# A change to a kernel

A Trainium2 kernel in raw Bass. Each change is traced through the code before it is run; then its result is given, and at the end why.

## The inputs

From the reference program:

~~~python
kernel_name = 'mk_adaln_ffn_d2_seqx_r8_7a10b1'
~~~

The reference program's inputs, by name, type and shape:

~~~text
x: float32 [128, 32, 128]
cond_8: float32 [128, 8]
L0_cond_W_base: float32 [128, 128]
L0_cond_b_base: float32 [128]
L0_cond_As: float32 [8, 16, 128]
L0_cond_Bs: float32 [8, 128, 16]
L0_ffn_weight: float32 [128, 128]
L0_ffn_gamma: float32 [128]
L0_ffn_beta: float32 [128]
L1_cond_skill_gate: float32 [8, 128, 512]
L1_cond_skill_up: float32 [8, 128, 512]
L1_cond_skill_down: float32 [8, 512, 128]
L1_cond_shared_gate: float32 [128, 512]
L1_cond_shared_up: float32 [128, 512]
L1_cond_shared_down: float32 [512, 128]
L1_ffn_w_gate: float32 [384, 128]
L1_ffn_w_up: float32 [384, 128]
L1_ffn_w_down: float32 [128, 384]
~~~

## The kernel

This version passes the check below. Parts that the changes do not touch are left out, as marked.

~~~python
from contextlib import ExitStack
import concourse.bass as bass
from concourse import mybir
F32 = mybir.dt.float32
F32R = mybir.dt.float32r
BF16 = mybir.dt.bfloat16
I32 = mybir.dt.int32
I16 = mybir.dt.int16
U16 = mybir.dt.uint16
U32 = mybir.dt.uint32
ALU = mybir.AluOpType
ACT = mybir.ActivationFunctionType
X = mybir.AxisListType.X
ADD, SUB, MUL = ALU.add, ALU.subtract, ALU.mult
RMAX = bass.bass_isa.ReduceOp.max
T = 32
E = 8
NT = 70
NSLOT = 288
CH = 18
RM = 12582912.0
EARLY = 3
class Queue:
    def __init__(self, sem):
        self.sem, self.n, self.items = sem, 0, []
    def do(self, fn, *waits, sig=True):
        self.n += bool(sig)
        self.items.append((waits, fn, self.sem if sig else None, 1))
        return (self.sem, self.n)
    def dma(self, fn, sem, count, *waits):
        self.items.append((waits, fn, sem, 16))
        return (sem, 16 * count)
    def wait(self, *waits):
        self.items.append((waits, None, None, 0))
    def emit(self, eng):
        seen = {}
        for waits, fn, sem, by in self.items:
            for s, v in waits:
                if v > seen.get(s.name, 0):
                    eng.wait_ge(s, v)
                    seen[s.name] = v
            if fn is not None:
                ins = fn(eng)
                if sem is not None:
                    ins.then_inc(sem, by)
def program(nc, x, cond, Wb, bb, As, Bs, fw, gamma, beta, sg, su, sd, hg, hu, hd, wg, wu, wd, out):
    ctx = ExitStack()
    with ctx:
        base = 16512
        off = [base]
        def at(name, shape, dt, o=None):
            n = 2 if dt in (BF16, I16, U16) else 4
            for d in shape[1:]:
                n *= d
            n = (n + 31) // 32 * 32
            if o is None:
                o = off[0]
                off[0] += n
            assert o + n <= 229344, (name, o + n)
            return nc.alloc_sbuf_tensor_at(name, shape, dt, offset=o)
        def sem(name):
            return ctx.enter_context(nc.semaphore(name))
        ps = ctx.enter_context(nc.psum_tensor("ps", [128, 4096], F32))
        bank = [ps[:, 512 * i:512 * i + 512] for i in range(8)]
        X1h = at("X1h", [128, T, 128], F32R)
        X1l = at("X1l", [128, T, 128], F32R)
        identF = at("identF", [128, 128], F32)
        identR = at("identR", [128, 128], F32R)
        WQ = at("WQ", [128, 9, 128], F32)
        Pm = at("Pm", [128, NSLOT], F32R)
        S = at("S", [128, 192], F32)
        S4 = at("S4", [128, 48], F32)
        etI = at("etI", [1, 72], I32)
        sidx = at("sidx", [128, 8], U32)
        R1 = off[0]
        WMh = [at(f"WMh{m}", [128, E * 512], F32R) for m in range(2)]
        WMl = [at(f"WMl{m}", [128, E * 512], F32R) for m in range(2)]
        WD = at("WD", [128, 2, E * 512], F32R)
        RB = off[0]
# ... lines 80 to 96 left out
        tern = at("tern", [128, 128], BF16)
        qT = at("qT", [128, T * 128], BF16, RB + 32768)
        o = RB + 16384
        wbr = at("wbr", [128, 128], F32, o)
        asr = at("asr", [128, 128], F32, o + 512)
# ... lines 102 to 111 left out
        tmpP = at("tmpP", [128, NSLOT], F32, o + 4224)
        ioi = at("ioi", [128, NSLOT], I32, o + 5376)
        etF = at("etF", [1, 72], F32, o + 6528)
        ST = at("ST", [128, 2, 52], F32, o + 7168)
        o = RB
        XW = CH * 128
        xg = [[at("xgh0", [128, XW], F32R, o + 40960), at("xgh1", [128, XW], F32R, o)],
# ... lines 119 to 125 left out
        SHh = [at(f"SHh{m}", [128, 512], F32R, o + 59392 + 2048 * m) for m in range(2)]
        SHl = [at(f"SHl{m}", [128, 512], F32R, o + 63488 + 2048 * m) for m in range(2)]
        SD = at("SD", [128, 2, 512], F32R, o + 67584)
        C = at("C", [128, T, 128], F32, R1)
        G0 = at("G0", [128, T, 128], F32, R1 + 16384)
        G1 = at("G1", [128, T, 128], F32, R1 + 32768)
        HSh = at("HSh", [128, 2, 4, 512], F32R, R1 + 49152)
        HSl = at("HSl", [128, 2, 4, 512], F32R, R1 + 65536)
        HbS = at("HbS", [128, 4, 512], F32, R1 + 81920)
        XCh = at("XCh", [128, 4096], F32R, R1 + 16384)
        XCl = at("XCl", [128, 4096], F32R, R1 + 32768)
        U = at("U", [128, 3, 4096], F32, R1 + 49152)
        G = at("G", [128, 3, 4096], F32, RB)
        WFh = at("WFh", [128, 6, 128], F32R, RB + 49152)
        WFl = at("WFl", [128, 6, 128], F32R, RB + 52224)
        WFd = at("WFd", [128, 3, 2, 128], F32R, RB + 55296)
        ob = at("ob", [128, 4, 512], F32, RB + 58368)
        tS = at("tS", [128, 4, 1024], F32, R1)
        C_i = at("C_i", [128, 4096], I16, RB + 40960)
        U_i = at("U_i", [128, 3 * 4096], I16, R1 + 49152)
        G_i = at("G_i", [128, 3 * 4096], I16, R1 + 16384)
        t_i = at("t_i", [128, 4, 1024], U16, R1 + 40960)
        UF = at("UF", [128, 6, 1024], F32, R1 + 73728)
        O_i = at("O_i", [128, 3, 4096], I16, R1 + 49152)
        Oh = at("Oh", [128, 3, 4096], F32R, RB)
        Ol = at("Ol", [128, 3, 4096], F32R, R1)
        yscr = nc.dram_tensor("yscr", (4 * NT, 4096), F32, kind="Internal").ap()
        pe, act, dve, pool, sp = (Queue(sem(n)) for n in ("s_pe", "s_act", "s_dve", "s_pool", "s_sp"))
        def tr(o_, i_, id_):
            return lambda e: e.transpose(o_, i_, id_)
        def mm(o_, l, r, start, stop):
            return lambda e: e.matmul(o_, l, r, start=start, stop=stop, skip_group_check=True)
        def cp(o_, i_):
            return lambda e: e.tensor_copy(o_, i_)
        def acp(o_, i_, func=ACT.Copy, **kw):
            return lambda e: e.activation(o_, i_, func, **kw)
        def tt(o_, a, b, op):
            return lambda e: e.tensor_tensor(o_, a, b, op)
        def ts(o_, a, s1, s2, op0, op1=ALU.bypass):
            return lambda e: e.tensor_scalar(o_, a, s1, s2, op0, op1)
        def stt(o_, a, s, b, op0, op1):
            return lambda e: e.scalar_tensor_tensor(out=o_, in0=a, scalar=s, in1=b, op0=op0, op1=op1)
        def red(o_, i_, op, absv=False):
            return lambda e: e.tensor_reduce(o_, i_, X, op, apply_absolute_value=absv)
        def split(src, hi, lo, *waits, free=()):
            a = act.do(acp(hi, src), *waits, *free)
            return a, dve.do(tt(lo, src, hi.bitcast(F32), SUB), a, *waits, *free)
        s_in = [sem(f"s_in{i}") for i in range(8)]
        s_stg = [sem(f"s_stg{i}") for i in range(4)]
        l_x, l_stg, stg_free = [], {}, {}
        def load_w(n):
            e_, m, b = n // 3, n % 3, n % 4
            src = (sg, su, sd)[m][e_]
            dst = stg[:, b, :]
            if m == 2:
                src, dst = src.rearrange("(c p) h -> p c h", p=128), dst.rearrange("p (c h) -> p c h", c=4)
            l_stg[n] = sp.dma(lambda e: e.dma_start(dst, src), s_stg[b], n // 4 + 1, *opt(stg_free, n - 4))
        def opt(d, k):
            return (d[k],) if k in d else ()
        l_cond = act.dma(lambda e: e.dma_start(S[:, 0:8], cond), s_in[0], 1)
        act.dma(lambda e: e.dma_start(asr[:, :], As.rearrange("e r c -> (e r) c")), s_in[1], 1)
        act.dma(lambda e: e.dma_start(bsr[:, :].rearrange("o (e r) -> o e r", e=E), Bs.rearrange("e o r -> o e r")), s_in[1], 2)
        l_w0 = act.dma(lambda e: e.dma_start(wbr[:, :], Wb), s_in[1], 3)
        def load_x(j):
            k = sem(f"s_x{j}")
            l_x.append(sp.dma(lambda e, j=j: e.dma_start(xin[:, 8 * j:8 * j + 8, :], x[:, 8 * j:8 * j + 8, :]), k, 1))
        load_x(0)
        load_w(0)
        load_w(1)
        load_x(1)
        sp.dma(lambda e: e.dma_start(fwr[:, :], fw), s_in[2], 1)
        sp.dma(lambda e: e.dma_start(S[:, 143:144], bb.rearrange("(n a) -> n a", a=1)), s_in[2], 2)
        load_x(2)
        sp.dma(lambda e: e.dma_start(S[:, 8:9], gamma.rearrange("(n a) -> n a", a=1)), s_in[2], 3)
        l_fw = sp.dma(lambda e: e.dma_start(S[:, 9:10], beta.rearrange("(n a) -> n a", a=1)), s_in[2], 4)
        load_x(3)
        load_w(2)
        load_w(3)
        pool.do(lambda e: e.memset(identF[:, :], 0.0))
        pool.do(lambda e: e.memset(ones[:, :], 1.0))
        k_io8 = pool.do(lambda e: e.iota(ioi[:, :], pattern=[[1, NSLOT]], base=0, channel_multiplier=0))
        k0 = pool.do(lambda e: e.memset(tri[:, :], 1.0))
        k_id = pool.do(lambda e: e.affine_select(out=identF[:, :], in_=identF[:, :], compare_op=ALU.not_equal, fill=1.0,
                                                 base=0, pattern=[[-1, 128]], channel_multiplier=1), k0)
        k_tri = pool.do(lambda e: e.affine_select(out=tri[:, :], in_=tri[:, :], compare_op=ALU.is_gt, fill=0.0,
                                                  base=0, pattern=[[1, 128]], channel_multiplier=-1), k0)
        nw = 0
        def split_w(count):
            nonlocal nw
            for n in range(nw, min(nw + count, 3 * E)):
                e_, m, b = n // 3, n % 3, n % 4
                ws = slice(512 * e_, 512 * e_ + 512)
                hi, lo = ((WMh[m][:, ws], WMl[m][:, ws]) if m < 2 else (WD[:, 0, ws], WD[:, 1, ws]))
                if n % 3 == 2 and n > 4:
                    a = pool.do(ts(hi, stg[:, b, :], 1.0, 0.0, MUL, ADD), l_stg[n])
                else:
                    a = act.do(acp(hi, stg[:, b, :]), l_stg[n])
                stg_free[n] = pool.do(tt(lo, stg[:, b, :], hi.bitcast(F32), SUB), a)
                if n + 4 < 3 * E:
                    load_w(n + 4)
# ... lines 226 to 314 left out
        def fill(k=1):
            for _ in range(k):
                next(routing, None)
        d_rm = dve.do(lambda e: e.memset(S4[:, 36:37], RM))
        RMC = S4[:, 36:37]
# ... lines 320 to 323 left out
        p_ = pe.do(tr(bank[7][:, 256:384], bsr[:, :], identF[:, :]))
        d_ws, a_ws = None, {}
        small = ((WbTh, WbTl), (AsTh, AsTl), (BTh, BTl))
        for i, (h_, l_) in enumerate(small):
            a_ws[i] = act.do(acp(h_[:, :], bank[7][:, 128 * i:128 * i + 128]), p_)
        fill(1)
        for i, (h_, l_) in enumerate(small):
# ... lines 331 to 334 left out
        def root(v, a):
            d_ = dve.do(lambda e: e.reciprocal(v[:, 36:40], v[:, 44:48]), a)
            yield
            d_ = dve.do(tt(v[:, 28:32], v[:, 36:40], v[:, 36:40], MUL), d_)
            yield
            d_ = dve.do(tt(v[:, 28:32], v[:, 28:32], v[:, 40:44], MUL), d_)
            yield
            d_ = dve.do(ts(v[:, 28:32], v[:, 28:32], -0.5, 1.5, MUL, ADD), d_)
            yield
            d_ = dve.do(tt(v[:, 44:48], v[:, 28:32], v[:, 36:40], MUL), d_)
            yield
            tok["st"] = dve.do(stt(v[:, 48:52], v[:, 24:28], -0.5, v[:, 44:48], MUL, MUL), d_)
        none = iter(())
        for n in range(13):
# ... lines 349 to 364 left out
            if 0 <= j < 8:
                a_zs[j] = act.do(acp(zs[:, :], AZ, ACT.Identity, bias=S[:, 143:144]), p_z[j], l_fw, *opt(p_n, j - 1))
                Z = A2[j % 2]
# ... lines 368 to 443 left out
        d_ = dve.do(red(S[:, 180:181], S[:, 184:192], ALU.max), d_red[7])
        def allmax(src, dst, d_):
            return pool.do(lambda e: e.partition_all_reduce(dst, src, 128, RMAX), d_)
        k_ = allmax(S[:, 180:181], S[:, 181:182], d_)
        d_ = dve.do(ts(S[:, 182:183], S[:, 181:182], 1e-8, 1.0 / 127, ALU.max, MUL), k_)
# ... lines 449 to 455 left out
        def quant(j):
            c = slice(512 * j, 512 * j + 512)
            a_q[j] = act.do(acp(xnT[:, c], xnT[:, c], ACT.Identity, scale=S[:, 183:184], bias=RMC), d_sa, d_rm)
            d_qt[j] = dve.do(ts(qT[:, c], xnT[:, c], RM, None, SUB), a_q[j], *lastA)
        def product(j):
            c = slice(512 * j, 512 * j + 512)
            for t in range(4):
                p_ = pe.do(mm(bank[j % 4][:, 128 * t:128 * t + 128], qT[:, c][:, 128 * t:128 * t + 128], tern[:, :],
                              True, True), d_qt[j], *opt(d_q, j - 4), sig=(t == 3))
            p_q[j] = p_
        def add_x(j):
            xj = xin[:, 4 * j:4 * j + 4, :].rearrange("p t c -> p (t c)")
            xh = X1h[:, 4 * j:4 * j + 4, :].rearrange("p t c -> p (t c)")
            xl = X1l[:, 4 * j:4 * j + 4, :].rearrange("p t c -> p (t c)")
            d_q[j] = dve.do(stt(xj, bank[j % 4], S[:, 180:181], xj, MUL, ADD), p_q[j])
            x_h[j] = act.do(acp(xh, xj), d_q[j])
            x_l[j] = pool.do(tt(xl, xj, xh.bitcast(F32), SUB), x_h[j])
        def early(j, part):
            nonlocal bx
            k = 4 + bx % 4
# ... lines 476 to 486 left out
        def expert_of(i):
            def ld(e):
                reg[i] = e.value_load(etI[0:1, i:i + 1], min_val=0, max_val=7 * 512)
            pe.items.append(((d_et,), ld, None, 0))
# ... lines 491 to 517 left out
            def wide(c):
                return c.rearrange("p (q a) -> p q a", a=1).broadcast_to([128, 36, 32])
# ... lines 520 to 530 left out
        BG, BU, BT, BY, BX = (bank[0], bank[1]), (bank[2], bank[3]), (bank[4], bank[5]), bank[6], bank[7]
# ... lines 532 to 576 left out
        def turn(i):
            b = i % 2
            for q in range(4):
                p_ = pe.do(tr(BT[b][:, 128 * q:128 * q + 128], Hb[:, b, 128 * q:128 * q + 128], identF[:, :]),
                           d_h[i], *fT[b], sig=(q == 3))
            fH[b] = (p_,)
            a = act.do(acp(HTh[:, b, :], BT[b]), p_, *fHT[b])
            s_ht[i] = dve.do(tt(HTl[:, b, :], BT[b], HTh[:, b, :].bitcast(F32), SUB), a)
            fT[b] = (s_ht[i],)
# ... lines 586 to 620 left out
        for i in range(NT + 2):
# ... lines 622 to 632 left out
            if nxt[1] < 4:
                if units[nxt]:
                    gather(nxt)
            elif i < NT:
                for j in range(4):
                    if units[("s", j)]:
# ... lines 639 to 643 left out
        l_g = None
        for k, D in enumerate((G0, G1)):
            l_g = pool.dma(lambda e, k=k, D=D: e.indirect_dma_start(
                out=D[:, :, :].rearrange("p t c -> p (t c)"), out_offset=None, in_=yscr[:, :],
                in_offset=bass.IndirectOffsetOnAxis(ap=sidx[:, k:k + 1], axis=0)), s_g, k + 1)
        fHS = [(), ()]
        h_lo, d_y, k_g, d_k = {}, {}, {}, {}
        d_c = []
        def shared_hidden(n):
            d_hb[n] = dve.do(tt(HbS[:, n % 4, :], Gb[:, n % 2, :], BU[n % 2], MUL), p_up[n], a_up[n], *opt(h_lo, n - 4), *moe_done)
            fU[n % 2] = (d_hb[n],)
        def shared_split(n):
            j, q = n // 4, n % 4
            a = act.do(acp(HSh[:, j % 2, q, :], HbS[:, n % 4, :]), d_hb[n], *fHS[j % 2], *moe_done)
            h_lo[n] = (dve if n < 5 or n > 29 else pool).do(tt(HSl[:, j % 2, q, :], HbS[:, n % 4, :], HSh[:, j % 2, q, :].bitcast(F32), SUB), a)
        def flat(A, j, a=0, b=4):
            return A[:, 4 * j + a:4 * j + b, :].rearrange("p t c -> p (t c)")
        def weigh(j):
            k_g[j] = pool.do(ts(flat(G0, j), flat(G0, j), S[:, 38:39], 0.0, MUL, ADD), l_g, d_w01)
            d_k[j] = dve.do(stt(flat(G0, j), flat(G1, j), S[:, 39:40], flat(G0, j), MUL, ADD), k_g[j])
        def shared_down(m):
            j, q = m // 4, m % 4
            B, ws = (BY, BT[0])[j % 2], slice(128 * (m % 4), 128 * (m % 4) + 128)
            hi, lo = HSh[:, j % 2, q, :], HSl[:, j % 2, q, :]
            pe.do(mm(B, SD[:, 0, ws], hi, q == 0, False), h_lo[m], *fYS[j % 2], sig=False)
            pe.do(mm(B, SD[:, 1, ws], hi, False, False), sig=False)
            p_ = pe.do(mm(B, SD[:, 0, ws], lo, False, q == 3), sig=(q == 3))
            if q == 3:
                fHS[j % 2] = (p_,)
                if j < EARLY:
                    d_y[j] = act.do(acp(flat(C, j), B), p_)
                else:
                    d_y[j] = dve.do(tt(flat(C, j), B, flat(C, j), ADD), p_, a_k[j])
                fYS[j % 2] = (d_y[j],)
        def turn_k(j):
            nonlocal fK
            for t in range(4):
                p_ = pe.do(tr(BT[1][:, 128 * t:128 * t + 128], G0[:, 4 * j + t, :], identF[:, :]), d_k[j], *fK, sig=(t == 3))
            if j < EARLY:
                d_y[j] = dve.do(tt(flat(C, j), BT[1], flat(C, j), ADD), p_, d_y[j])
                fK = (d_y[j],)
            else:
                a_k[j] = act.do(acp(flat(C, j), BT[1]), p_)
                fK = (a_k[j],)
        def largest_c(j):
            d_c.append(dve.do(red(S[:, 184 + j:185 + j], flat(C, j), ALU.max, True), d_y[j]))
        fK, a_k = moe_done, {}
        fYS = [(*fY, moe_done[1]), (*fY, moe_done[1])]
        def turn_wf(g_):
            nonlocal d_wf
            for q in range(3):
                p_ = pe.do(tr(BX[:, 128 * q:128 * q + 128], WQ[:, 3 * g_ + q, :], identF[:, :]), *fX, *opt(a_wf, g_ - 1),
                           *((d_wf,) if d_wf else ()), tok["wq"], *opt(d_hb, 15), sig=(q == 2))
            if g_ < 2:
                h_ = WFh[:, 3 * g_:3 * g_ + 3, :].rearrange("p k c -> p (k c)")
                l_ = WFl[:, 3 * g_:3 * g_ + 3, :].rearrange("p k c -> p (k c)")
            else:
                h_, l_ = WFd[:, :, 0, :], WFd[:, :, 1, :]
            src = BX[:, 0:384] if g_ < 2 else BX[:, 0:384].rearrange("p (k c) -> p k c", k=3)
            a_wf[g_], d_wf = split(src, h_, l_, p_)
        a_wf, d_wf = {}, None
        turns = {11: 0, 13: 1, 15: 2, 16: 3, 20: 4, 24: 5, 28: 6, 30: 7}
        largest = {13: 0, 15: 1, 16: 2, 18: 3, 22: 4, 26: 5, 30: 6}
        for n in range(34):
# ... lines 708 to 715 left out
            if n in turns:
                turn_k(turns[n])
            if n < 16 and units[("s", 4 + n // 4)]:
                gather(("s", 4 + n // 4))
            if n in (18, 20, 22):
                turn_wf((n - 18) // 2)
            if n % 2 and 9 <= n < 25:
                weigh((n - 9) // 2)
            if n in largest:
                largest_c(largest[n])
        largest_c(7)
        end2 = [(pe.sem, pe.n), (act.sem, act.n), (dve.sem, dve.n), (pool.sem, pool.n)]
        act.do(acp(S[:, 11:12], S[:, 13:14], ACT.Sigmoid))
        MX, SX, IX, SU, IU, SG_, IG, SGQ, S2, I2, S3, I3, _, _, _, SXQ, SGR = range(48, 65)
        def col(k):
            return S[:, k:k + 1]
        d_ = dve.do(red(S[:, 60:61], S[:, 184:192], ALU.max), *d_c)
        k_ = allmax(S[:, 60:61], col(MX), d_)
        d_ = dve.do(ts(col(SX), col(MX), 1.0 / 32767, 1e-12, MUL, ALU.max), k_)
        d_ix = dve.do(lambda e: e.reciprocal(col(IX), col(SX)), d_)
        d_sxq = dve.do(ts(col(SXQ), col(SX), 1.0 / 32767, None, MUL), d_)
        d_xc = {}
        def quant_c(j):
            cs = slice(512 * j, 512 * j + 512)
            a = act.do(acp(C_i[:, cs], flat(C, j), ACT.Identity, scale=col(IX)), d_ix, *end2)
            if j % 2:
                k_ = pool.do(ts(flat(C, j), C_i[:, cs], 1.0, 0.0, MUL, ADD), a)
                a = act.do(acp(XCh[:, cs], C_i[:, cs]), a)
                d_xc[j] = pool.do(tt(XCl[:, cs], flat(C, j), XCh[:, cs].bitcast(F32), SUB), a, k_, *end2)
            else:
                a = pool.do(ts(XCh[:, cs], C_i[:, cs], 1.0, 0.0, MUL, ADD), a, *end2) if j else act.do(acp(XCh[:, cs], C_i[:, cs]), a)
                d_xc[j] = dve.do(tt(XCl[:, cs], C_i[:, cs], XCh[:, cs].bitcast(F32), SUB), a, *end2)
        bi = 0
        fb = {k: tuple(end2) for k in range(8)}
        dred = []
        def up_gate(w_, j):
            nonlocal bi
            D, m = (U, G)[w_], 64 + 24 * w_ + 3 * j
            cs = slice(512 * j, 512 * j + 512)
            for q in range(3):
                k = bi % 8
                B = bank[k]
                wh, wl = WFh[:, 3 * w_ + q, :], WFl[:, 3 * w_ + q, :]
                pe.do(mm(B, wh, XCh[:, cs], True, False), d_xc[j], d_wf, *fb[k], sig=False)
                pe.do(mm(B, wl, XCh[:, cs], False, False), sig=False)
                p_ = pe.do(mm(B, wh, XCl[:, cs], False, True))
                a = act.do(acp(D[:, q, cs], B), p_, *end2)
                fb[k] = (a,)
                dred.append(dve.do(red(S[:, m + q:m + q + 1], D[:, q, cs], ALU.max, True), a))
                bi += 1
        def scale_of(w_):
            k1 = 61 + w_
            d_ = dve.do(red(col(k1), S[:, 64 + 24 * w_:88 + 24 * w_], ALU.max), dred[-1])
            k_ = allmax(col(k1), col(MX), d_)
            sc, iv = (SU, IU) if w_ == 0 else (SG_, IG)
            d_ = dve.do(ts(col(sc), col(MX), col(SXQ), 1e-12, MUL, ALU.max), k_, d_sxq)
            d_ = dve.do(lambda e, iv=iv, sc=sc: e.reciprocal(col(iv), col(sc)), d_)
            return dve.do(tt(col(iv), col(iv), col(SX), MUL), d_)
        order = ((0, 0), (0, 1), (0, 2), (1, 0), (0, 3), (0, 4), (1, 1), (0, 5), (1, 2), (0, 6), (1, 3), (0, 7),
                 (1, 4), (1, 5), (1, 6), (1, 7))
        quant_c(0)
        quant_c(1)
        for w_, j in order:
            if w_ == 0 and j + 2 < 8:
                quant_c(j + 2)
            up_gate(w_, j)
            if (w_, j) == (0, 7):
                d_su = scale_of(0)
        endu = (pe.sem, pe.n)
        Uf = U[:, :, :].rearrange("p k n -> p (k n)")
        Gf = G[:, :, :].rearrange("p k n -> p (k n)")
        edge = (0, 256, 768, *range(1536, 11777, 1024), 12288)
        NP = len(edge) - 1
        def pc(p):
            return slice(edge[p], edge[p + 1])
        def part(A, k, p):
            return A[:, k, 0:edge[p + 1] - edge[p]]
        ON_POOL = (2, 4, 6, 8, 10)
        PIECES = (0, 1, 3, 2, 5, 4, 7, 6, 9, 8, 11, 10, 12, 13)
        THEN = {0: (0,), 1: (1,), 3: (3,), 5: (5, 2), 7: (7, 4), 9: (9, 6), 11: (11, 8), 12: (12,), 13: (10, 13)}
        k_f = {}
        k_u = {}
        def whole_u(p):
            k_u[p] = pool.do(ts(U_i[:, pc(p)], Uf[:, pc(p)], col(IU), 0.0, MUL, ADD), d_su, *opt(k_u, p - 1))
        for p in range(7):
            whole_u(p)
        d_s = scale_of(1)
        a_g, a_s, k_t, d_y2, g3 = {}, {}, {}, {}, {}
        d_sgq = dve.do(ts(col(SGQ), col(SG_), 1.0 / 65536, None, MUL), d_s)
        d_sgq = dve.do(ts(col(SGR), col(SGQ), 1.0 / 32767, None, MUL), d_sgq)
        for n in range(NP + 1):
            if n < NP:
                a_g[n] = act.do(acp(G_i[:, pc(n)], Gf[:, pc(n)], ACT.Identity, scale=col(IG)), d_s, endu)
            p = n - 1
            if 0 <= p < NP:
                a_s[p] = act.do(acp(part(tS, p % 4, p), G_i[:, pc(p)], ACT.Sigmoid, scale=col(SG_)), a_g[p], endu, *opt(k_t, p - 4))
                k_t[p] = pool.do(ts(part(t_i, p % 4, p), part(tS, p % 4, p), 65536.0, 0.0, MUL, ADD), a_s[p], *opt(d_y2, p - 4))
                d_y2[p] = dve.do(tt(Gf[:, pc(p)], G_i[:, pc(p)], part(t_i, p % 4, p), MUL), k_t[p], a_g[p])
                k = p + 5
                if 7 <= k < NP:
                    whole_u(k)
                elif NP <= k < NP + len(ON_POOL):
                    r_ = ON_POOL[k - NP]
                    k_f[r_] = pool.do(ts(part(UF, k - NP, r_), U_i[:, pc(r_)], 1.0, 0.0, MUL, ADD), k_u[NP - 1])
                if p:
                    g3[p - 1] = dve.do(red(S[:, 65 + p:66 + p], Gf[:, pc(p - 1)], ALU.max, True), d_y2[p - 1])
        g3[NP - 1] = dve.do(red(S[:, 65 + NP:66 + NP], Gf[:, pc(NP - 1)], ALU.max, True), d_y2[NP - 1])
        d_ = dve.do(red(col(61), S[:, 66:66 + NP], ALU.max), g3[NP - 1])
        k_ = allmax(col(61), col(MX), d_)
        d_s2 = dve.do(ts(col(S2), col(MX), col(SGR), 1e-12, MUL, ALU.max), k_, d_sgq)
        d_ = dve.do(lambda e: e.reciprocal(col(I2), col(S2)), d_s2)
        d_s = dve.do(tt(col(I2), col(I2), col(SGQ), MUL), d_)
        d_i3 = dve.do(tt(col(I3), col(S2), col(SU), MUL), d_s2)
        d_i3 = dve.do(ts(col(SGR), col(I3), 1.0 / 32767, None, MUL), d_i3)
        o = {}
        for p in PIECES:
            a = act.do(acp(G_i[:, pc(p)], Gf[:, pc(p)], ACT.Identity, scale=col(I2)), d_s)
            if p in ON_POOL:
                a = act.do(acp(Gf[:, pc(p)], G_i[:, pc(p)]), a)
                o[p] = pool.do(tt(Gf[:, pc(p)], Gf[:, pc(p)], part(UF, ON_POOL.index(p), p), MUL), a, k_f[p])
            else:
                o[p] = dve.do(tt(Gf[:, pc(p)], G_i[:, pc(p)], U_i[:, pc(p)], MUL), a, k_u[NP - 1])
            for r_ in THEN.get(p, ()):
                d_ = dve.do(red(S[:, 66 + r_:67 + r_], Gf[:, pc(r_)], ALU.max, True), d_, o[r_])
        d_ = dve.do(red(col(61), S[:, 66:66 + NP], ALU.max), d_)
        k_x, l_o = {}, {}
        def whole(j):
            xh = X1h[:, 4 * j:4 * j + 4, :].rearrange("p t c -> p (t c)").bitcast(F32)
            xl = X1l[:, 4 * j:4 * j + 4, :].rearrange("p t c -> p (t c)").bitcast(F32)
            k_x[j] = pool.do(tt(ob[:, j % 4, :], xh, xl, ADD), *opt(l_o, j - 4), endu)
        whole(0)
        whole(1)
        k_ = allmax(col(61), col(MX), d_)
        d_ = dve.do(ts(col(S3), col(MX), col(SGR), 1e-12, MUL, ALU.max), k_, d_i3)
        d_ = dve.do(lambda e: e.reciprocal(col(62), col(S3)), d_)
        d_s = dve.do(tt(col(I3), col(I3), col(62), MUL), d_)
        s_ob = [sem(f"s_ob{k}") for k in range(4)]
        o_, d_o = {}, {}
        def quant_o(j):
            cs = slice(512 * j, 512 * j + 512)
            for q in (slice(0, 1), slice(1, 2), slice(2, 3)) if j < 1 else (slice(0, 3),):
                a = act.do(acp(O_i[:, q, cs], G[:, q, cs], ACT.Identity, scale=col(I3)), d_s)
                if j % 2:
                    a = pool.do(ts(Oh[:, q, cs], O_i[:, q, cs], 1.0, 0.0, MUL, ADD), a)
                else:
                    a = act.do(acp(Oh[:, q, cs], O_i[:, q, cs]), a)
                o_[j] = dve.do(tt(Ol[:, q, cs], O_i[:, q, cs], Oh[:, q, cs].bitcast(F32), SUB), a)
        p_o = {}
        def down_o(j):
            for t in range(4):
                c1 = slice(512 * j + 128 * t, 512 * j + 128 * t + 128)
                z = ps[:, 1024 * (j % 4) + 256 * t:1024 * (j % 4) + 256 * t + 256]
                for q in range(3):
                    pe.do(mm(z.rearrange("p (a n) -> p a n", a=2), Oh[:, q, c1], WFd[:, q, :, :], q == 0, False),
                          o_[j], *opt(d_o, j - 4), sig=False)
                    p_o[j, t] = pe.do(mm(z[:, 0:128], Ol[:, q, c1], WFd[:, q, 0, :], False, q == 2), sig=(q == 2 and t % 2))
        def add_o(j):
            r = j % 4
            if j >= 2:
                whole(j)
            for t in (0, 2) if j == 7 else (0,):
                w = 2 if j == 7 else 4
                zz = ps[:, 1024 * r + 256 * t:1024 * r + 256 * (t + w)].rearrange("p (t a n) -> p a t n", a=2, n=128)
                o3 = ob[:, r, 128 * t:128 * (t + w)].rearrange("p (t n) -> p t n", n=128)
                d_ = dve.do(stt(o3, zz[:, 0], col(S3), o3, MUL, ADD), p_o[j, t + w - 1], k_x[j])
                d_o[j] = dve.do(stt(o3, zz[:, 1], col(S3), o3, MUL, ADD), d_)
                l_o[j] = sp.dma(lambda e, t=t, w=w, o3=o3: e.dma_start(out[:, 4 * j + t:4 * j + t + w, :], o3),
                                s_ob[r], j // 4 + 1 + (t > 0), d_o[j])
        for n in range(10):
            if n < 8:
                quant_o(n)
            if 1 <= n < 9:
                down_o(n - 1)
            if n >= 2:
                add_o(n - 2)
        sp.wait(*(l_o[j] for j in range(4, 8)))
        block = ctx.enter_context(nc.Block())
        @block.sync
        def _(e):
            sp.emit(e)
        @block.gpsimd
        def _(e):
            pool.emit(e)
        @block.scalar
        def _(e):
            act.emit(e)
        @block.vector
        def _(e):
            dve.emit(e)
        @block.tensor
        def _(e):
            pe.emit(e)
_INS = ['x', 'cond_8', 'L0_cond_W_base', 'L0_cond_b_base', 'L0_cond_As', 'L0_cond_Bs', 'L0_ffn_weight', 'L0_ffn_gamma',
        'L0_ffn_beta', 'L1_cond_skill_gate', 'L1_cond_skill_up', 'L1_cond_skill_down', 'L1_cond_shared_gate',
        'L1_cond_shared_up', 'L1_cond_shared_down', 'L1_ffn_w_gate', 'L1_ffn_w_up', 'L1_ffn_w_down']
def kernel(**inputs):
# ... lines 912 to 917 left out
    for name in _INS:
        a = _np.ascontiguousarray(inputs[name])
        arrays[f"in_{name}_dram"] = a
        args.append(nc.dram_tensor(f"in_{name}_dram", a.shape, _mybir.dt.from_np(a.dtype), kind="ExternalInput").ap())
    args.append(nc.dram_tensor("out_0_dram", (128, 32, 128), _mybir.dt.float32, kind="ExternalOutput").ap())
    program(nc, *args)
    r = _run(nc, [arrays], core_ids=[0])
    return r.results[0]["out_0_dram"]
~~~

## The check

Each version is built for the chip and then run in the instruction-level simulator with its race detector on. The run must end, and the outputs must be finite and agree with the reference within bounds. A version can fail by a data race, a semaphore race, a deadlock, NaN or inf, wrong values, a read of memory that it has not written, or a refusal by the build. The simulator fills memory that was never written with NaN and refuses most reads of bytes that still belong to an earlier tile.

## Change 1, to the kernel above

~~~diff
--- before.py
+++ after.py
@@ -126,6 +126,8 @@
         SHh = [at(f"SHh{m}", [128, 512], F32R, o + 59392 + 2048 * m) for m in range(2)]
         SHl = [at(f"SHl{m}", [128, 512], F32R, o + 63488 + 2048 * m) for m in range(2)]
         SD = at("SD", [128, 2, 512], F32R, o + 67584)
+        X1w = at("X1w", [128, 4096], F32, base)
+        X1v = at("X1v", [128, 4096], F32, base + 16384)
         C = at("C", [128, T, 128], F32, R1)
         G0 = at("G0", [128, T, 128], F32, R1 + 16384)
         G1 = at("G1", [128, T, 128], F32, R1 + 32768)
@@ -138,17 +140,12 @@
         G = at("G", [128, 3, 4096], F32, RB)
         WFh = at("WFh", [128, 6, 128], F32R, RB + 49152)
         WFl = at("WFl", [128, 6, 128], F32R, RB + 52224)
-        WFd = at("WFd", [128, 3, 2, 128], F32R, RB + 55296)
-        ob = at("ob", [128, 4, 512], F32, RB + 58368)
+        WFd = at("WFd", [128, 3, 128], F32, RB + 55296)
         tS = at("tS", [128, 4, 1024], F32, R1)
-        C_i = at("C_i", [128, 4096], I16, RB + 40960)
-        U_i = at("U_i", [128, 3 * 4096], I16, R1 + 49152)
-        G_i = at("G_i", [128, 3 * 4096], I16, R1 + 16384)
+        C_i = at("C_i", [128, 4096], I16, RB + 58368)
+        U_i = at("U_i", [128, 3 * 4096], I16, R1 + 16384)
         t_i = at("t_i", [128, 4, 1024], U16, R1 + 40960)
-        UF = at("UF", [128, 6, 1024], F32, R1 + 73728)
         O_i = at("O_i", [128, 3, 4096], I16, R1 + 49152)
-        Oh = at("Oh", [128, 3, 4096], F32R, RB)
-        Ol = at("Ol", [128, 3, 4096], F32R, R1)
         yscr = nc.dram_tensor("yscr", (4 * NT, 4096), F32, kind="Internal").ap()
         pe, act, dve, pool, sp = (Queue(sem(n)) for n in ("s_pe", "s_act", "s_dve", "s_pool", "s_sp"))
         def tr(o_, i_, id_):
@@ -694,12 +691,12 @@
             for q in range(3):
                 p_ = pe.do(tr(BX[:, 128 * q:128 * q + 128], WQ[:, 3 * g_ + q, :], identF[:, :]), *fX, *opt(a_wf, g_ - 1),
                            *((d_wf,) if d_wf else ()), tok["wq"], *opt(d_hb, 15), sig=(q == 2))
-            if g_ < 2:
-                h_ = WFh[:, 3 * g_:3 * g_ + 3, :].rearrange("p k c -> p (k c)")
-                l_ = WFl[:, 3 * g_:3 * g_ + 3, :].rearrange("p k c -> p (k c)")
-            else:
-                h_, l_ = WFd[:, :, 0, :], WFd[:, :, 1, :]
-            src = BX[:, 0:384] if g_ < 2 else BX[:, 0:384].rearrange("p (k c) -> p k c", k=3)
+            src = BX[:, 0:384]
+            if g_ == 2:
+                a_wf[g_] = act.do(acp(WFd[:, :, :].rearrange("p k c -> p (k c)"), src), p_)
+                return
+            h_ = WFh[:, 3 * g_:3 * g_ + 3, :].rearrange("p k c -> p (k c)")
+            l_ = WFl[:, 3 * g_:3 * g_ + 3, :].rearrange("p k c -> p (k c)")
             a_wf[g_], d_wf = split(src, h_, l_, p_)
         a_wf, d_wf = {}, None
         turns = {11: 0, 13: 1, 15: 2, 16: 3, 20: 4, 24: 5, 28: 6, 30: 7}
@@ -726,161 +723,181 @@
         largest_c(7)
         end2 = [(pe.sem, pe.n), (act.sem, act.n), (dve.sem, dve.n), (pool.sem, pool.n)]
         act.do(acp(S[:, 11:12], S[:, 13:14], ACT.Sigmoid))
-        MX, SX, IX, SU, IU, SG_, IG, SGQ, S2, I2, S3, I3, _, _, _, SXQ, SGR = range(48, 65)
+        SX, IX, SU, IU, SG_, IG, SGQ, S2, I2, S3, I3, SXQ, SGR, TMP, MXC, MXG, MXU, MX2, MX3, RC = range(44, 64)
+        GM, UM, G2M, OM = 66, 78, 90, 104
         def col(k):
             return S[:, k:k + 1]
-        d_ = dve.do(red(S[:, 60:61], S[:, 184:192], ALU.max), *d_c)
-        k_ = allmax(S[:, 60:61], col(MX), d_)
-        d_ = dve.do(ts(col(SX), col(MX), 1.0 / 32767, 1e-12, MUL, ALU.max), k_)
+        def slot(s):
+            return ps[:, 1024 * s:1024 * s + 1024]
+        def sloti(s):
+            return slot(s).bitcast(I32)
+        Uf = U[:, :, :].rearrange("p k n -> p (k n)")
+        Gf = G[:, :, :].rearrange("p k n -> p (k n)")
+        def pc(p):
+            return slice(1024 * p, 1024 * p + 1024)
+        d_ = dve.do(red(col(TMP), S[:, 184:192], ALU.max), *d_c)
+        k_ = allmax(col(TMP), col(MXC), d_)
+        d_ = dve.do(ts(col(SX), col(MXC), 1.0 / 32767, 1e-12, MUL, ALU.max), k_)
         d_ix = dve.do(lambda e: e.reciprocal(col(IX), col(SX)), d_)
         d_sxq = dve.do(ts(col(SXQ), col(SX), 1.0 / 32767, None, MUL), d_)
-        d_xc = {}
+        xch, xcl = {}, {}
         def quant_c(j):
             cs = slice(512 * j, 512 * j + 512)
             a = act.do(acp(C_i[:, cs], flat(C, j), ACT.Identity, scale=col(IX)), d_ix, *end2)
+            hi = XCh[:, cs].bitcast(F32)
+            if j == 0:
+                xch[j] = act.do(acp(XCh[:, cs], C_i[:, cs]), a)
+            else:
+                xch[j] = pool.do(ts(XCh[:, cs], C_i[:, cs], 1.0, 0.0, MUL, ADD), a, *end2)
             if j % 2:
                 k_ = pool.do(ts(flat(C, j), C_i[:, cs], 1.0, 0.0, MUL, ADD), a)
-                a = act.do(acp(XCh[:, cs], C_i[:, cs]), a)
-                d_xc[j] = pool.do(tt(XCl[:, cs], flat(C, j), XCh[:, cs].bitcast(F32), SUB), a, k_, *end2)
+                xcl[j] = pool.do(tt(XCl[:, cs], flat(C, j), hi, SUB), xch[j], k_)
             else:
-                a = pool.do(ts(XCh[:, cs], C_i[:, cs], 1.0, 0.0, MUL, ADD), a, *end2) if j else act.do(acp(XCh[:, cs], C_i[:, cs]), a)
-                d_xc[j] = dve.do(tt(XCl[:, cs], C_i[:, cs], XCh[:, cs].bitcast(F32), SUB), a, *end2)
-        bi = 0
-        fb = {k: tuple(end2) for k in range(8)}
-        dred = []
-        def up_gate(w_, j):
-            nonlocal bi
-            D, m = (U, G)[w_], 64 + 24 * w_ + 3 * j
-            cs = slice(512 * j, 512 * j + 512)
-            for q in range(3):
-                k = bi % 8
-                B = bank[k]
-                wh, wl = WFh[:, 3 * w_ + q, :], WFl[:, 3 * w_ + q, :]
-                pe.do(mm(B, wh, XCh[:, cs], True, False), d_xc[j], d_wf, *fb[k], sig=False)
+                xcl[j] = dve.do(tt(XCl[:, cs], C_i[:, cs], hi, SUB), xch[j], *end2)
+        fs = {s: tuple(end2) for s in range(4)}
+        g_red, u_red = {}, {}
+        def unit(w_, q, jp, s):
+            wh, wl = WFh[:, 3 * w_ + q, :], WFl[:, 3 * w_ + q, :]
+            for h in range(2):
+                j, B = 2 * jp + h, bank[2 * s + h]
+                cs = slice(512 * j, 512 * j + 512)
+                pe.do(mm(B, wh, XCh[:, cs], True, False), xch[j], d_wf, *fs[s], sig=False)
                 pe.do(mm(B, wl, XCh[:, cs], False, False), sig=False)
-                p_ = pe.do(mm(B, wh, XCl[:, cs], False, True))
-                a = act.do(acp(D[:, q, cs], B), p_, *end2)
-                fb[k] = (a,)
-                dred.append(dve.do(red(S[:, m + q:m + q + 1], D[:, q, cs], ALU.max, True), a))
-                bi += 1
-        def scale_of(w_):
-            k1 = 61 + w_
-            d_ = dve.do(red(col(k1), S[:, 64 + 24 * w_:88 + 24 * w_], ALU.max), dred[-1])
-            k_ = allmax(col(k1), col(MX), d_)
-            sc, iv = (SU, IU) if w_ == 0 else (SG_, IG)
-            d_ = dve.do(ts(col(sc), col(MX), col(SXQ), 1e-12, MUL, ALU.max), k_, d_sxq)
-            d_ = dve.do(lambda e, iv=iv, sc=sc: e.reciprocal(col(iv), col(sc)), d_)
+                p_ = pe.do(mm(B, wh, XCl[:, cs], False, True), xcl[j])
+            p = 4 * q + jp
+            a = act.do(acp((Uf, Gf)[w_][:, pc(p)], slot(s)), p_, *end2)
+            fs[s] = (a,)
+            return p, a
+        def largest_of(D, p, m, tok_):
+            return dve.do(red(S[:, m + p:m + p + 1], D[:, pc(p)], ALU.max, True), tok_)
+        def scale_of(sc, iv, mx):
+            d_ = dve.do(ts(col(sc), col(mx), col(SXQ), 1e-12, MUL, ALU.max), k_mx[mx], d_sxq)
+            d_ = dve.do(lambda e: e.reciprocal(col(iv), col(sc)), d_)
             return dve.do(tt(col(iv), col(iv), col(SX), MUL), d_)
-        order = ((0, 0), (0, 1), (0, 2), (1, 0), (0, 3), (0, 4), (1, 1), (0, 5), (1, 2), (0, 6), (1, 3), (0, 7),
-                 (1, 4), (1, 5), (1, 6), (1, 7))
+        k_mx = {}
+        def whole_max(m, n, mx, d_):
+            d_ = dve.do(red(col(mx), S[:, m:m + n], ALU.max), d_)
+            k_mx[mx] = allmax(col(mx), col(mx), d_)
         quant_c(0)
         quant_c(1)
-        for w_, j in order:
-            if w_ == 0 and j + 2 < 8:
-                quant_c(j + 2)
-            up_gate(w_, j)
-            if (w_, j) == (0, 7):
-                d_su = scale_of(0)
+        s = 0
+        for jp in range(4):
+            for q in range(3):
+                if jp < 3 and q:
+                    quant_c(2 * jp + 1 + q)
+                p, a = unit(1, q, jp, s % 4)
+                s += 1
+                g_red[p] = largest_of(Gf, p, GM, a)
+        whole_max(GM, 12, MXG, g_red[p])
+        a_g, a_s, k_t, d_y2, g2_red = {}, {}, {}, {}, {}
+        k_x = {}
+        def gate_q(p):
+            s_ = (2, 3, 0, 1)[p % 4]
+            a_g[p] = act.do(acp(sloti(s_), Gf[:, pc(p)], ACT.Identity, scale=col(IG)), d_ig, *fs[s_])
+        def gate_s(p):
+            s_ = (2, 3, 0, 1)[p % 4]
+            a_s[p] = act.do(acp(tS[:, p % 4, :], sloti(s_), ACT.Sigmoid, scale=col(SG_)), a_g[p], *xcl.values(),
+                            *opt(k_t, p - 4))
+        def gate_t(p):
+            k_t[p] = pool.do(ts(t_i[:, p % 4, :], tS[:, p % 4, :], 65536.0, 0.0, MUL, ADD), a_s[p], endu, *opt(d_y2, p - 4))
+        def gate_y(p):
+            s_ = (2, 3, 0, 1)[p % 4]
+            d_y2[p] = dve.do(tt(Gf[:, pc(p)], sloti(s_), t_i[:, p % 4, :], MUL), k_t[p])
+            fs[s_] = (d_y2[p],)
+        order = [(q, jp) for jp in range(4) for q in range(3)]
+        for n, (q, jp) in enumerate(order):
+            p, a = unit(0, q, jp, n % 2)
+            u_red[p] = largest_of(Uf, p, UM, a)
+            if n == 0:
+                d_ig = scale_of(SG_, IG, MXG)
+                d_ = dve.do(ts(col(SGQ), col(SG_), 1.0 / 65536, None, MUL), d_ig)
+                d_sgr = dve.do(ts(col(SGR), col(SGQ), 1.0 / 32767, None, MUL), d_)
+                for j in range(8):
+                    cs = slice(512 * j, 512 * j + 512)
+                    k_x[j] = pool.do(tt(X1w[:, cs], X1w[:, cs], X1v[:, cs], ADD), *end2)
+            if n == 3:
+                gate_q(0)
+            if n == 6:
+                gate_s(0)
+            if n == 9:
+                gate_q(1)
         endu = (pe.sem, pe.n)
-        Uf = U[:, :, :].rearrange("p k n -> p (k n)")
-        Gf = G[:, :, :].rearrange("p k n -> p (k n)")
-        edge = (0, 256, 768, *range(1536, 11777, 1024), 12288)
-        NP = len(edge) - 1
-        def pc(p):
-            return slice(edge[p], edge[p + 1])
-        def part(A, k, p):
-            return A[:, k, 0:edge[p + 1] - edge[p]]
-        ON_POOL = (2, 4, 6, 8, 10)
-        PIECES = (0, 1, 3, 2, 5, 4, 7, 6, 9, 8, 11, 10, 12, 13)
-        THEN = {0: (0,), 1: (1,), 3: (3,), 5: (5, 2), 7: (7, 4), 9: (9, 6), 11: (11, 8), 12: (12,), 13: (10, 13)}
-        k_f = {}
-        k_u = {}
-        def whole_u(p):
-            k_u[p] = pool.do(ts(U_i[:, pc(p)], Uf[:, pc(p)], col(IU), 0.0, MUL, ADD), d_su, *opt(k_u, p - 1))
-        for p in range(7):
-            whole_u(p)
-        d_s = scale_of(1)
-        a_g, a_s, k_t, d_y2, g3 = {}, {}, {}, {}, {}
-        d_sgq = dve.do(ts(col(SGQ), col(SG_), 1.0 / 65536, None, MUL), d_s)
-        d_sgq = dve.do(ts(col(SGR), col(SGQ), 1.0 / 32767, None, MUL), d_sgq)
-        for n in range(NP + 1):
-            if n < NP:
-                a_g[n] = act.do(acp(G_i[:, pc(n)], Gf[:, pc(n)], ACT.Identity, scale=col(IG)), d_s, endu)
-            p = n - 1
-            if 0 <= p < NP:
-                a_s[p] = act.do(acp(part(tS, p % 4, p), G_i[:, pc(p)], ACT.Sigmoid, scale=col(SG_)), a_g[p], endu, *opt(k_t, p - 4))
-                k_t[p] = pool.do(ts(part(t_i, p % 4, p), part(tS, p % 4, p), 65536.0, 0.0, MUL, ADD), a_s[p], *opt(d_y2, p - 4))
-                d_y2[p] = dve.do(tt(Gf[:, pc(p)], G_i[:, pc(p)], part(t_i, p % 4, p), MUL), k_t[p], a_g[p])
-                k = p + 5
-                if 7 <= k < NP:
-                    whole_u(k)
-                elif NP <= k < NP + len(ON_POOL):
-                    r_ = ON_POOL[k - NP]
-                    k_f[r_] = pool.do(ts(part(UF, k - NP, r_), U_i[:, pc(r_)], 1.0, 0.0, MUL, ADD), k_u[NP - 1])
-                if p:
-                    g3[p - 1] = dve.do(red(S[:, 65 + p:66 + p], Gf[:, pc(p - 1)], ALU.max, True), d_y2[p - 1])
-        g3[NP - 1] = dve.do(red(S[:, 65 + NP:66 + NP], Gf[:, pc(NP - 1)], ALU.max, True), d_y2[NP - 1])
-        d_ = dve.do(red(col(61), S[:, 66:66 + NP], ALU.max), g3[NP - 1])
-        k_ = allmax(col(61), col(MX), d_)
-        d_s2 = dve.do(ts(col(S2), col(MX), col(SGR), 1e-12, MUL, ALU.max), k_, d_sgq)
+        k_u, k_f = {}, {}
+        def u_q(p):
+            k_u[p] = pool.do(ts(U_i[:, pc(p)], Uf[:, pc(p)], col(IU), 0.0, MUL, ADD), d_iu, endu)
+        ON_POOL = (1, 4, 6, 8, 10)
+        d_ = dve.do(red(col(MXU), S[:, UM:UM + 12], ALU.max), u_red[p])
+        gate_t(0)
+        k_mx[MXU] = allmax(col(MXU), col(MXU), d_)
+        for n in range(12):
+            if n:
+                gate_s(n)
+                gate_t(n)
+            gate_y(n)
+            if n == 0:
+                d_iu = scale_of(SU, IU, MXU)
+            if n < 10:
+                gate_q(n + 2)
+            if n:
+                u_q(n - 1)
+                g2_red[n - 1] = largest_of(Gf, n - 1, G2M, d_y2[n - 1])
+        u_q(11)
+        whole = largest_of(Gf, 11, G2M, d_y2[11])
+        whole_max(G2M, 12, MX2, whole)
+        for p in ON_POOL:
+            k_f[p] = pool.do(ts(Uf[:, pc(p)], U_i[:, pc(p)], 1.0, 0.0, MUL, ADD), k_u[p])
+        d_s2 = dve.do(ts(col(S2), col(MX2), col(SGR), 1e-12, MUL, ALU.max), k_mx[MX2], d_sgr)
         d_ = dve.do(lambda e: e.reciprocal(col(I2), col(S2)), d_s2)
-        d_s = dve.do(tt(col(I2), col(I2), col(SGQ), MUL), d_)
-        d_i3 = dve.do(tt(col(I3), col(S2), col(SU), MUL), d_s2)
+        d_i2 = dve.do(tt(col(I2), col(I2), col(SGQ), MUL), d_)
+        d_i3 = dve.do(tt(col(I3), col(S2), col(SU), MUL), d_s2, d_iu)
         d_i3 = dve.do(ts(col(SGR), col(I3), 1.0 / 32767, None, MUL), d_i3)
-        o = {}
-        for p in PIECES:
-            a = act.do(acp(G_i[:, pc(p)], Gf[:, pc(p)], ACT.Identity, scale=col(I2)), d_s)
-            if p in ON_POOL:
-                a = act.do(acp(Gf[:, pc(p)], G_i[:, pc(p)]), a)
-                o[p] = pool.do(tt(Gf[:, pc(p)], Gf[:, pc(p)], part(UF, ON_POOL.index(p), p), MUL), a, k_f[p])
-            else:
-                o[p] = dve.do(tt(Gf[:, pc(p)], G_i[:, pc(p)], U_i[:, pc(p)], MUL), a, k_u[NP - 1])
-            for r_ in THEN.get(p, ()):
-                d_ = dve.do(red(S[:, 66 + r_:67 + r_], Gf[:, pc(r_)], ALU.max, True), d_, o[r_])
-        d_ = dve.do(red(col(61), S[:, 66:66 + NP], ALU.max), d_)
-        k_x, l_o = {}, {}
-        def whole(j):
-            xh = X1h[:, 4 * j:4 * j + 4, :].rearrange("p t c -> p (t c)").bitcast(F32)
-            xl = X1l[:, 4 * j:4 * j + 4, :].rearrange("p t c -> p (t c)").bitcast(F32)
-            k_x[j] = pool.do(tt(ob[:, j % 4, :], xh, xl, ADD), *opt(l_o, j - 4), endu)
-        whole(0)
-        whole(1)
-        k_ = allmax(col(61), col(MX), d_)
-        d_ = dve.do(ts(col(S3), col(MX), col(SGR), 1e-12, MUL, ALU.max), k_, d_i3)
-        d_ = dve.do(lambda e: e.reciprocal(col(62), col(S3)), d_)
-        d_s = dve.do(tt(col(I3), col(I3), col(62), MUL), d_)
+        pieces = (0, 1, 2, 3, 4, 5, 6, 7, 8, 9, 10, 11)
+        o_, late = {}, []
+        for n, p in enumerate(pieces):
+            s_ = n % 4
+            for h in (slice(0, 512), slice(512, 1024)) if n == 0 else (slice(0, 1024),):
+                cs = slice(1024 * p + h.start, 1024 * p + h.stop)
+                a = act.do(acp(sloti(s_)[:, h], Gf[:, cs], ACT.Identity, scale=col(I2)), d_i2, *fs[s_])
+                if p in ON_POOL:
+                    a = act.do(acp(Gf[:, cs], sloti(s_)[:, h]), a)
+                    o_[p] = pool.do(tt(Gf[:, cs], Gf[:, cs], Uf[:, cs], MUL), a, k_f[p])
+                    late.append(p)
+                else:
+                    a = o_[p] = dve.do(tt(Gf[:, cs], sloti(s_)[:, h], U_i[:, cs], MUL), a, k_u[p])
+            fs[s_] = (a,)
+            if p not in ON_POOL:
+                d_ = largest_of(Gf, p, OM, o_[p])
+                if len(late) > 1 or p == 11:
+                    d_ = largest_of(Gf, late[0], OM, o_[late.pop(0)])
+        for p in late:
+            d_ = largest_of(Gf, p, OM, o_[p])
+        whole_max(OM, 12, MX3, d_)
+        d_ = dve.do(ts(col(S3), col(MX3), col(SGR), 1e-12, MUL, ALU.max), k_mx[MX3], d_i3)
+        d_ = dve.do(lambda e: e.reciprocal(col(RC), col(S3)), d_)
+        d_s = dve.do(tt(col(I3), col(I3), col(RC), MUL), d_)
         s_ob = [sem(f"s_ob{k}") for k in range(4)]
-        o_, d_o = {}, {}
+        p_o, l_o = {}, {}
         def quant_o(j):
             cs = slice(512 * j, 512 * j + 512)
             for q in (slice(0, 1), slice(1, 2), slice(2, 3)) if j < 1 else (slice(0, 3),):
                 a = act.do(acp(O_i[:, q, cs], G[:, q, cs], ACT.Identity, scale=col(I3)), d_s)
-                if j % 2:
-                    a = pool.do(ts(Oh[:, q, cs], O_i[:, q, cs], 1.0, 0.0, MUL, ADD), a)
-                else:
-                    a = act.do(acp(Oh[:, q, cs], O_i[:, q, cs]), a)
-                o_[j] = dve.do(tt(Ol[:, q, cs], O_i[:, q, cs], Oh[:, q, cs].bitcast(F32), SUB), a)
-        p_o = {}
+                eng = pool if j % 2 else dve
+                o_[j] = eng.do(ts(G[:, q, cs], O_i[:, q, cs], 1.0, 0.0, MUL, ADD), a)
         def down_o(j):
             for t in range(4):
                 c1 = slice(512 * j + 128 * t, 512 * j + 128 * t + 128)
-                z = ps[:, 1024 * (j % 4) + 256 * t:1024 * (j % 4) + 256 * t + 256]
                 for q in range(3):
-                    pe.do(mm(z.rearrange("p (a n) -> p a n", a=2), Oh[:, q, c1], WFd[:, q, :, :], q == 0, False),
-                          o_[j], *opt(d_o, j - 4), sig=False)
-                    p_o[j, t] = pe.do(mm(z[:, 0:128], Ol[:, q, c1], WFd[:, q, 0, :], False, q == 2), sig=(q == 2 and t % 2))
+                    p_o[j, t] = pe.do(mm(bank[j][:, 128 * t:128 * t + 128], G[:, q, c1], WFd[:, q, :], q == 0, q == 2),
+                                      o_[j], a_wf[2], sig=(q == 2 and t % 2))
         def add_o(j):
-            r = j % 4
-            if j >= 2:
-                whole(j)
-            for t in (0, 2) if j == 7 else (0,):
-                w = 2 if j == 7 else 4
-                zz = ps[:, 1024 * r + 256 * t:1024 * r + 256 * (t + w)].rearrange("p (t a n) -> p a t n", a=2, n=128)
-                o3 = ob[:, r, 128 * t:128 * (t + w)].rearrange("p (t n) -> p t n", n=128)
-                d_ = dve.do(stt(o3, zz[:, 0], col(S3), o3, MUL, ADD), p_o[j, t + w - 1], k_x[j])
-                d_o[j] = dve.do(stt(o3, zz[:, 1], col(S3), o3, MUL, ADD), d_)
-                l_o[j] = sp.dma(lambda e, t=t, w=w, o3=o3: e.dma_start(out[:, 4 * j + t:4 * j + t + w, :], o3),
-                                s_ob[r], j // 4 + 1 + (t > 0), d_o[j])
+            w = 2 if j == 7 else 4
+            for t in range(0, 4, w):
+                cs = slice(512 * j + 128 * t, 512 * j + 128 * (t + w))
+                z = bank[j][:, 128 * t:128 * (t + w)]
+                d_o = dve.do(stt(X1w[:, cs], z, col(S3), X1w[:, cs], MUL, ADD), p_o[j, t + w - 1], k_x[j])
+                l_o[j] = sp.dma(lambda e, cs=cs, t=t, w=w: e.dma_start(
+                    out[:, 4 * j + t:4 * j + t + w, :].rearrange("p t c -> p (t c)"), X1w[:, cs]),
+                    s_ob[j % 4], j // 4 + 1 + (t > 0), d_o)
         for n in range(10):
             if n < 8:
                 quant_o(n)
~~~

### Trace

1. The diff, hunk by hunk.
   - Names: X1w and X1v are fp32 views over X1h and X1l. WFd becomes [128,3,128] F32. C_i moves to RB+58368 and U_i to R1+16384. ob, G_i, UF, Oh and Ol go.
   - `turn_wf`: g_ == 2 is one ACT copy into WFd, without a split.
   - Scalar columns: renumbered 44..63, with maxima at 66, 78, 90 and 104.
   - `quant_c`: separate tokens xch and xcl.
   - `unit`: works on two-bank slots, all gate units first, then up units in slots 0 and 1.
   - Gate chain: int32 values sit in PSUM slots.
   - Product pieces: int32 in slots 0..3.
   - Tail: fp32 matmuls into bank[j], added in place into X1w.

2. Bytes. R1 = 16512+32768+512+512+4608+1152+768+192+288+32 = 57344, and RB = R1+98304 = 155648. C_i ends at 155648+58368+8192 = 222208, below 229344. C_i lies over SHh and SHl; its writer waits `*end2`, which includes the PE count, so their readers are done. WFd ends at RB+56832, before C_i.

3. Do U_i and t_i trample operands still in use? U_i covers R1+16384..40960 (XCh and half of XCl), and t_i covers R1+40960..49152 (the rest of XCl). `u_q` and `gate_t` both wait `endu`, the PE count after the last unit, and both are called after it is assigned. PE itself waited on every xch and xcl, so the writers are done too. This closes.

4. tS lies over C. `gate_s` waits `*xcl.values()`. For odd j, xcl waits `k_` and reads C itself; for even j it waits xch, which waits the ACT read. All C readers are therefore finished. Slots of tS are reused behind `opt(k_t, p - 4)`, and t_i behind `opt(d_y2, p - 4)`.

5. X1w: `k_x[j]` adds X1v in place after `*end2`, which covers the ACT and Pool writers of X1h and X1l and the PE readers. Bytes are initialised under the old names. `turn_wf(2)` writes WFd by ACT, and PE waits `a_wf[2]` in `down_o`. The kept d_wf is that of g_ = 1, and it covers WFh and WFl through the split. After `turn_wf(2)`, BX is next reused by a unit waiting end2.

6. Columns: twenty names fill 44..63; 66..77, 78..89, 90..101 and 104..115 are disjoint. `allmax(col(mx), col(mx), d_)` now works in place in a single call ordered after its producer; the printed lines show nothing that breaks it.

7. Slots in the unit loops. Gate units run slots 0,1,2,3 three times, each waiting `fs[s]`, which is end2 in the first round and then the ACT copy that emptied it. Up units use n % 2. gate_q(0) at n = 3 writes slot 2, gate_q(1) at n = 9 writes slot 3; both wait the last gate copy there. gate_q(2) writes slot 0 behind the up copy of n = 10. gate_q(4) in slot 2 waits d_y2[0], which waits k_t[0], which waits a_s[0]. So both readers are covered.

8. Is there a wait cycle? ACT at n = 3 waits d_ig. The vector queue computes it right after the n = 0 maximum, waiting only allmax of MXG, placed on Pool before k_x. gate_t(0) precedes the MXU allmax on Pool and needs only ACT and endu; gate_y(0) precedes the scale on the vector queue and needs only gate_t(0). No cycle appears.

9. Operand legality. ACT writes int32 to PSUM, a 4-byte dtype, which the Trainium skill's PSUM page allows. Vector products take one PSUM input, sloti, and one SBUF input. Pool works on Gf, Uf and U_i only, all SBUF. The halves of piece 0 are banks 0 and 1, so ACT filling the second half does not meet the vector read of the first.

10. O_i overlays U. `d_s` follows the OM maximum, and every ON_POOL piece reaches a maximum through `late.pop(0)` or the trailing loop: 1 after 5, 4 after 7, 6 after 9, 8 after 11, 10 at the end. So Uf is done before O_i is written, and the slots are drained before `down_o`.

11. Tail, first trips. `down_o(0)` writes bank[0], four groups of 128 columns, three matmuls each. start at q == 0 clears bits of the bank, but earlier groups are complete by then. `add_o(0)` has w = 4 and waits p_o[0, 3], the increment on the last matmul of bank 0. A middle trip, j = 4, touches bank 4 only and likewise waits for t = 3. Closed for j < 7.

12. Last trip, j = 7. w = 2, so the loop takes t = 0 and t = 2. For t = 0 the wait is `p_o[j, t + w - 1]` = p_o[7, 1], signalled by `sig=(q == 2 and t % 2)` at t = 1. The vector read is then `z = bank[j][:, 0:256]`. On PE, the next six matmuls write bank[7][:, 256:512] for t = 2 and 3. Does any line hold them until the read ends? `down_o` waits only `o_[j], a_wf[2]`; the old `*opt(d_o, j - 4)` is gone, and would not order this anyway. Nothing orders the pair.

13. Why the split tail was safe before: z began at 1024*(j % 4) + 256*t, so t = 0,1 lay in one 512-column bank and t = 2,3 in the next. The new packing places all four groups in bank 7, on the same 128 partitions. The Trainium skill's PSUM page says a TensorE write and a VectorE read of one bank and quadrant at once collide even on disjoint columns, and that the guard must be by bank.

14. Timing: PE has six fp32 matmuls left after the signal. The vector queue has only the j = 6 addition before it, whose matmuls precede all of j = 7. So the read can start while those writes run.

15. Output semaphores: s_ob3 gets 16 for j = 3 and 32 more for j = 7; the final wait of 48 is the full total, and no lower value is waited for. Closed.

16. Weighing: the slot reuse, overlays and queue order close. One access pair does not: the vector read of bank 7 for the first half of j = 7 against PE writes of its second half. It is unordered on every schedule and the overlap is likely. The forecast is a PSUM bank conflict in the last output group.

Verdict before the run: it fails with a data race (chance of passing: 9 in 100).

### Result

The version read memory that it had not written, or went out of bounds.

~~~text
RuntimeError: Attempt to read data for sbuf tensor X1w_113 (id: 70) accessed memory that's potentially conflicting with
  - X1h_49 (line 60, 
~~~

## Trying a fix

The simulator refused a read through X1w_113 (id 70) because its bytes still belong to X1h_49; "line 60" goes with X1h, and the rest is cut. Change 1 lays X1w at `base`, exactly over X1h, and X1v at `base + 16384`, over X1l. The first use of either view is the operands of `k_x[j]`. Step 5 counts the old writes as enough, but neither view had been written. `*end2` supplies order, not ownership. The repair must read both halves through X1h and X1l, as `whole` did, and write X1w; later additions and stores then read written X1w bytes. Renaming only the first operand would leave the same slip in X1v, which goes. The unordered bank 7 pair of steps 12 and 13 is mended too, by waiting `p_o[j, 3]`.

~~~diff
--- before.py
+++ after.py
@@ -128,5 +128,4 @@
         SD = at("SD", [128, 2, 512], F32R, o + 67584)
         X1w = at("X1w", [128, 4096], F32, base)
-        X1v = at("X1v", [128, 4096], F32, base + 16384)
         C = at("C", [128, T, 128], F32, R1)
         G0 = at("G0", [128, T, 128], F32, R1 + 16384)
@@ -815,5 +814,7 @@
                 for j in range(8):
                     cs = slice(512 * j, 512 * j + 512)
-                    k_x[j] = pool.do(tt(X1w[:, cs], X1w[:, cs], X1v[:, cs], ADD), *end2)
+                    xh = X1h[:, 4 * j:4 * j + 4, :].rearrange("p t c -> p (t c)").bitcast(F32)
+                    xl = X1l[:, 4 * j:4 * j + 4, :].rearrange("p t c -> p (t c)").bitcast(F32)
+                    k_x[j] = pool.do(tt(X1w[:, cs], xh, xl, ADD), *end2)
             if n == 3:
                 gate_q(0)
@@ -895,5 +896,5 @@
                 cs = slice(512 * j + 128 * t, 512 * j + 128 * (t + w))
                 z = bank[j][:, 128 * t:128 * (t + w)]
-                d_o = dve.do(stt(X1w[:, cs], z, col(S3), X1w[:, cs], MUL, ADD), p_o[j, t + w - 1], k_x[j])
+                d_o = dve.do(stt(X1w[:, cs], z, col(S3), X1w[:, cs], MUL, ADD), p_o[j, 3], k_x[j])
                 l_o[j] = sp.dma(lambda e, cs=cs, t=t, w=w: e.dma_start(
                     out[:, 4 * j + t:4 * j + t + w, :].rearrange("p t c -> p (t c)"), X1w[:, cs]),
~~~

Each `k_x[j]` reads 512 columns under their written names and takes over only those bytes as X1w; later trips read untouched columns. The original's `whole_u` overwrote U with U_i in the same manner and passed. The new wait names the existing signal at t = 3, so it adds no count or cycle, and both halves of j = 7 read a finished bank. The remaining risk is a fault in the rewritten gate chain that the early stop hid. Chance of passing: 77 in 100.

The patched version passed the check.

The pass confirms that the refused read is gone; the patched version was not run on a chip. For that read the program does the same work, with ownership now stated truly. The wait on `p_o[j, 3]` cures the bank 7 pair by the code, but no run tested it alone. It gives up overlapping the first addition of j = 7 with the remaining matmuls; separate banks for the halves, as the original tail had, would keep that, with a wait for the last read of any bank taken over.

## Why change 1 failed

By the check's statement, most reads of bytes that still belong to an earlier tile are refused, and the statement makes no exception for a read that is ordered. The passing kernel was protected because `whole` read the owners by bitcast.

For the reported read only the checker objects. By the code, address, element width and layout match, and `*end2` orders the printed writers, so the repair reads the same bytes.

The trace in hindsight. Step 1 already misnamed the pair: it called X1w and X1v "fp32 views", but `at` returns `nc.alloc_sbuf_tensor_at(...)`, which makes a new tensor with its own name. Step 5 then wrote "Bytes are initialised under the old names" and closed on the order given by `*end2`. No printed line before the first read writes either new name, so the refusal could be seen before the run.

The second fault, in steps 12 and 13, is a sound reading. The refused read comes earlier, because `add_o(7)` waits `k_x[7]`, so no run showed the bank pair. The patched version does not have it: both additions of j = 7 wait for the last matmul in bank 7. Step 16 carried the error of step 5 on by writing that the overlays close, so the verdict named a data race and not the refused read. Step 9 is also false in writing that Pool works on Gf, Uf and U_i only: `gate_t` has it read tS and write t_i, and `quant_c` and `k_x` give it further operands. Those are all in SBUF too, so this slip had no part in the failure.

To carry over. When a change lays a new tensor name over bytes of an earlier tensor, find the first access through that name to each range of those bytes. If it is a read, this simulator in most cases refuses it even when semaphores order it, whereas a bitcast view of the owning tensor is accepted.
